# A change to a kernel

A Trainium2 kernel in raw Bass. Each change is traced through the code before it is run; then its result is given, and at the end why.

## The inputs

From the reference program:

~~~python
kernel_name = 'mk_xattn_ffn_d1_seqx_r4_cf50e4'
~~~

The reference program's inputs, by name, type and shape:

~~~text
x: float32 [2, 1024, 256]
ctx_1024: float32 [2, 77, 256]
mask_1xSxS2_ff0: float32 [1, 1024, 77]
L0_xattn_kernel_q: float32 [256, 256]
L0_xattn_bias_q: float32 [256]
L0_xattn_kernel_k: float32 [256, 256]
L0_xattn_bias_k: float32 [256]
L0_xattn_kernel_v: float32 [256, 256]
L0_xattn_bias_v: float32 [256]
L0_ffn_gate_w: float32 [256, 32]
L0_ffn_shared_gate_w: float32 [256, 512]
L0_ffn_shared_up_w: float32 [256, 512]
L0_ffn_shared_down_w: float32 [512, 256]
L0_ffn_routed_gate_w: float32 [32, 256, 512]
L0_ffn_routed_up_w: float32 [32, 256, 512]
L0_ffn_routed_down_w: float32 [32, 512, 256]
~~~

## The kernel

This version passes the check below. Parts that the changes do not touch are left out, as marked.

~~~python
from contextlib import ExitStack
import concourse.bass as bass
from concourse import mybir
ALU = mybir.AluOpType
ACT = mybir.ActivationFunctionType
AX = mybir.AxisListType
F32 = mybir.dt.float32
BF16 = mybir.dt.bfloat16
I32 = mybir.dt.int32
U32 = mybir.dt.uint32
P = 128
def build_cross_attention_moe(nc, x, ctx_in, mask, wq, bq, wk, bk, wv, bv, gate_w,
                              sh_gate_w, sh_up_w, sh_down_w, ex_gate_w, ex_up_w, ex_down_w, out):
    B, S, D = x.shape
    KV = ctx_in.shape[1]
    NE = gate_w.shape[1]
    FF = sh_gate_w.shape[1]
    T = B * S
    NT = T // P
    NTB = S // P
    NU = NT // 2
    KD = D // P
    KF = FF // P
    GT = 512
    NG = T // GT
    HALVES = 2
    LW = P // HALVES
    MAX_CHUNKS = NE + (T - NE) // LW
    MAX_PAIRS = (MAX_CHUNKS + 1) // 2
    FH, DH = FF // HALVES, D // HALVES
    RING = 8
    SORTED_RING = 4
    EPS = 1e-5
    SCALE = float(D) ** -0.5
    LOG_LW = LW.bit_length() - 1
# ... lines 36 to 39 left out
    sorted_rows = nc.dram_tensor("sorted_rows", [T, D], F32, kind="Internal").ap()
    sorted_t = sorted_rows.rearrange("(i p) d -> p i d", p=P)
    slot_rows = nc.dram_tensor("slot_rows", [2 * MAX_PAIRS * LW, D], F32, kind="Internal").ap()
    slot_c = slot_rows.rearrange("(c t) (a d) -> c a t d", t=LW, a=HALVES)
    with ExitStack() as st:
        def sb(name, shape, dt=F32):
            return st.enter_context(nc.sbuf_tensor(name, shape, dt))
        def sem(name):
            return st.enter_context(nc.semaphore(name))
        bank = [st.enter_context(nc.psum_tensor(f"bank{i}", [P, 512], F32)) for i in range(8)]
        ident = sb("ident", [P, P])
        before = sb("before", [P, P], BF16)
# ... lines 52 to 60 left out
        def carve(parts, *shape):
            n = 1
            for s_ in shape:
                n *= s_
            a = taken[0]
            taken[0] += n
            assert taken[0] <= 2 * KF * GT
            view = h_place[0:parts, a:a + n]
            if len(shape) == 2:
                view = view.rearrange("p (a b) -> p a b", a=shape[0])
            return view
        h_s = h_place[:].rearrange("p (g m t) -> p g m t", g=2, m=KF)
# ... lines 73 to 88 left out
        x1 = sb("x1", [P, NT, D])
        xs_flat = sb("xs_flat", [P, KD * (T + LW)])
        xn = xs_flat[:, 0:NT * D].rearrange("p (i d) -> p i d", i=NT)
# ... lines 92 to 109 left out
        xnT = sb("xnT", [P, KD, T])
# ... lines 111 to 113 left out
        half_tanh = sb("half_tanh", [P, NT])
        score = sb("score", [P, NT])
# ... lines 116 to 135 left out
        shg = sb("shg", [P, KD, FF])
        shu = sb("shu", [P, KD, FF])
        shd = sb("shd", [P, KF, D])
# ... lines 139 to 153 left out
        shared_in = sem("shared_in")
# ... lines 155 to 179 left out
        x1_ready = sem("x1_ready")
        ln2_stats = sem("ln2_stats")
        rstd2_ready = sem("rstd2_ready")
        xn2_ready = sem("xn2_ready")
        tE = sem("tE")
        xnT_ready = sem("xnT_ready")
        gate_ready = sem("gate_ready")
        top_ready = sem("top_ready")
        tanh_ready = sem("tanh_ready")
        xs_ready = sem("xs_ready")
        onehot_ready = sem("onehot_ready")
        ranks_ready = sem("ranks_ready")
        pos_ready = sem("pos_ready")
        slot_ready = sem("slot_ready")
        begin_done = sem("begin_done")
        tX = sem("tX")
        xsT_ready = sem("xsT_ready")
        table_ready = sem("table_ready")
        sh_gu = sem("sh_gu")
        sh_silu = sem("sh_silu")
        sh_h = sem("sh_h")
        sh_down = sem("sh_down")
        residual_ready = sem("residual_ready")
        x_ready = sem("x_ready")
        g_done = sem("g_done")
        u_done = sem("u_done")
        silu_done = sem("silu_done")
        h_ready = sem("h_ready")
        hT_done = sem("hT_done")
        hT_ready = sem("hT_ready")
        down_done = sem("down_done")
        y_ready = sem("y_ready")
        sum_ready = sem("sum_ready")
        pool_waited = sem("pool_waited")
        PARTS = "p (t n) -> p t n"
        FLAT = "p a b -> p (a b)"
        FREE1, FREE2, FREE_H = 1, 2, 4
        def pair_count(eng):
            return eng.value_load(pair_n[0:1, 0:1], min_val=NE // 2, max_val=MAX_PAIRS)
        block = st.enter_context(nc.Block())
        @block.sync
        def _(sp):
            def load_expert(e, s):
                sp.dma_start(ring_gu[:, s, 0], ex_gate_w[bass.ds(e, 1)].rearrange("a (k p) f -> p (a k) f", p=P)).then_inc(gu_in[s], 16)
                sp.dma_start(ring_gu[:, s, 1], ex_up_w[bass.ds(e, 1)].rearrange("a (k p) f -> p (a k) f", p=P)).then_inc(gu_in[s], 16)
                sp.dma_start(ring_d[:, s], ex_down_w[bass.ds(e, 1)].rearrange("a (m p) d -> p (a m) d", p=P)).then_inc(d_in[s], 16)
            sp.dma_start(x1[:, 0:4], x_t[:, 0:4]).then_inc(x_in[0], 16)
            sp.dma_start(ctx_sb, ctx_in.rearrange("b k d -> k b d")).then_inc(ctx_w_in, 16)
            for dst, src in ((wk_sb, wk), (wq_sb, wq), (wv_sb, wv)):
                sp.dma_start(dst, src.rearrange("(k p) d -> p k d", p=P)).then_inc(ctx_w_in, 16)
            for dst, src in ((bq_row, bq), (bk_row, bk), (bv_row, bv)):
                sp.dma_start(dst[:], src.rearrange("(a d) -> a d", a=1)).then_inc(ctx_w_in, 16)
            sp.dma_start(mask_sb, mask[0].rearrange("(i p) k -> p i k", p=P)).then_inc(mask_in, 16)
            for g in range(1, 4):
                sp.dma_start(x1[:, 4 * g:4 * g + 4], x_t[:, 4 * g:4 * g + 4]).then_inc(x_in[g], 16)
            sp.dma_start(gate_sb[:], gate_w.rearrange("(k p) e -> p k e", p=P)).then_inc(gate_in, 16)
            sp.dma_start(shg[:], sh_gate_w.rearrange("(k p) f -> p k f", p=P)).then_inc(shared_in, 16)
            sp.dma_start(shu[:], sh_up_w.rearrange("(k p) f -> p k f", p=P)).then_inc(shared_in, 16)
            sp.dma_start(shd[:], sh_down_w.rearrange("(m p) d -> p m d", p=P)).then_inc(shared_in, 16)
            for s in range(RING):
                load_expert(s, s)
            sp.wait_ge(scattered, 16 * NT)
            sp.wait_ge(slot_ready, 2)
            for u in range(NU):
                b = u % SORTED_RING
                if u >= SORTED_RING:
                    sp.wait_ge(tX, u - SORTED_RING + 1)
                sp.dma_start(sorted_pair[b], sorted_t[:, 2 * u:2 * u + 2]).then_inc(sorted_in[b], 16)
            sp.wait_ge(table_ready, 2)
            with sp.Fori(0, NE // RING - 1) as it:
                for s in range(RING):
                    e = RING * it + s
                    end = sp.value_load(chunk_end[0:1, bass.ds(e, 1)], min_val=1, max_val=MAX_CHUNKS)
                    sp.wait_ge(down_done, HALVES * end)
                    load_expert(e + RING, s)
            for u in range(NU):
                sp.wait_ge(sum_ready, u + 1)
                sp.dma_start(out_t[:, 2 * u:2 * u + 2], x1[:, 2 * u:2 * u + 2]).then_inc(out_done, 16)
            sp.wait_ge(out_done, 16 * NU)
        @block.gpsimd
        def _(pool):
            steps = [0]
            def step(ins):
                steps[0] += 1
                ins.then_inc(pool_step, 1)
                pool.wait_ge(pool_step, steps[0])
            g_ = nc.gpsimd
            step(g_.memset(ident[:], 0.0))
            g_.affine_select(out=ident[:], in_=ident[:], compare_op=ALU.not_equal, fill=1.0, base=0,
                             pattern=[[-1, P]], channel_multiplier=1).then_inc(consts, 1)
            g_.memset(ones_row[:], 1.0).then_inc(consts, 1)
            g_.memset(power[:], -0.5).then_inc(consts, 1)
            step(g_.memset(zeros[:], 0.0))
            g_.dma_start(slot_rows[NE * LW:].rearrange("(p r) d -> p r d", p=P),
                         zeros[:].to_broadcast([P, (2 * MAX_PAIRS - NE) * LW // P, D])).then_inc(zeros_out, 16)
            pool.wait_ge(consts, 3)
            for g in range(4):
                a = 4 * g
                pool.wait_ge(ln1_stats, 4 * g + 4)
                step(g_.tensor_scalar(var1[:, a:a + 4], mv1[:, a:a + 4, 1], EPS, None, ALU.add))
                step(g_.tensor_tensor(rstd1[:, a:a + 4], var1[:, a:a + 4], power[:, 0:4], ALU.pow))
                step(g_.tensor_tensor(shift1[:, a:a + 4], mv1[:, a:a + 4, 0], rstd1[:, a:a + 4], ALU.mult))
                g_.tensor_scalar(shift1[:, a:a + 4], shift1[:, a:a + 4], -1.0, None, ALU.mult).then_inc(rstd1_ready, 1)
            g_.memset(ones_bf[:], 1.0).then_inc(consts, 1)
            step(g_.memset(before[:], 0.0))
            g_.affine_select(out=before[:], in_=before[:], compare_op=ALU.is_ge, fill=1.0, base=0,
                             pattern=[[-1, P]], channel_multiplier=1).then_inc(consts, 1)
            g_.iota(iota_row[:], pattern=[[1, P]], base=0, channel_multiplier=0,
                    allow_small_or_imprecise_dtypes=True).then_inc(consts, 1)
            g_.iota(iota_p[:], pattern=[[0, 1]], base=0, channel_multiplier=1,
                    allow_small_or_imprecise_dtypes=True).then_inc(consts, 1)
            g_.memset(ones_scan[:], 1.0).then_inc(consts, 1)
            def rstd_2(u):
                a = 2 * u
                pool.wait_ge(ln2_stats, 2 * u + 2)
                step(g_.tensor_scalar(var2[:, a:a + 2], mv2[:, a:a + 2, 1], EPS, None, ALU.add))
                g_.tensor_tensor(rstd2[:, a:a + 2], var2[:, a:a + 2], power[:, 0:2], ALU.pow).then_inc(rstd2_ready, 1)
            def scaled(u):
                a = 2 * u
                pool.wait_ge(tanh_ready, u + 1)
                step(g_.tensor_scalar(score[:, a:a + 2], half_tanh[:, a:a + 2], 0.5, 0.5, ALU.mult, ALU.add))
                pool.wait_ge(tE, u + 1)
                for i in (a, a + 1):
                    g_.tensor_scalar(xn[:, i], xn[:, i], score[:, i:i + 1], None, ALU.mult).then_inc(xs_ready, 1)
            for t in range(4, NU + 7):
                if 0 <= t - 7 < NU:
                    scaled(t - 7)
                if 0 <= t - 4 < NU:
                    rstd_2(t - 4)
            pool.wait_ge(xs_ready, NT)
            pool.wait_ge(pos_ready, 1)
            for i in range(NT):
                g_.indirect_dma_start(
                    out=sorted_rows, out_offset=bass.IndirectOffsetOnAxis(ap=pos[:, i:i + 1], axis=0),
                    in_=xn[:, i, :], in_offset=None).then_inc(scattered, 16)
            pool.wait_ge(scattered, 16 * NT)
            g_.memset(xsT[:, :, T:T + LW], 0.0).then_inc(xsT_ready, 1)
            pool.wait_ge(table_ready, 2)
            pairs = pair_count(pool)
            for q in (0, 1):
                pool.wait_ge(y_stored[q], 16 * pairs)
            pool.sem_inc(pool_waited, 1)
            for i in range(NT):
                g_.indirect_dma_start(
                    out=y_t[:, i, :], out_offset=None, in_=slot_rows,
                    in_offset=bass.IndirectOffsetOnAxis(ap=slot_i[:, i:i + 1], axis=0)).then_inc(y_in[i // 2], 16)
        @block.vector
        def _(dve):
            v = nc.vector
            steps = [0]
            def step(ins):
                steps[0] += 1
                ins.then_inc(dve_step, 1)
                dve.wait_ge(dve_step, steps[0])
            def layer_stats(u, stats, mv, done):
                a = 2 * u
                steps[0] += 1
                v.bn_stats(stats[:, a], x1[:, a]).then_inc(dve_step, 1)
                step(v.bn_stats(stats[:, a + 1], x1[:, a + 1]))
                for i in (a, a + 1):
                    v.bn_aggr(mv[:, i], stats[:, i]).then_inc(done, 1)
            def stage_mask(u):
                a = 2 * u
                dve.wait_ge(logits_ready, u + 1)
                c = 2 * (u % 3)
                if u >= 3:
                    dve.wait_ge(tP, u - 2)
                step(v.tensor_tensor(probs[:, c:c + 2], bank[1][:, 0:2 * KV].rearrange(PARTS, t=2),
                                     mask_b[:, a // NTB, a % NTB:a % NTB + 2], ALU.add))
                v.tensor_reduce(nmax[:, a:a + 2], probs[:, c:c + 2], AX.X, ALU.max, negate=True).then_inc(s_ready, 1)
            def stage_x1(u):
                a = 2 * u
                dve.wait_ge(p_ready, 2 * u + 2)
                step(v.reciprocal(rsum[:, a:a + 2], psum_p[:, a:a + 2]))
                dve.wait_ge(av_ready, u + 1)
                dve.wait_ge(xn_ready, 2 * u + 2)
                for j in (0, 1):
                    v.scalar_tensor_tensor(out=x1[:, a + j], in0=bank[3][:, j * D:(j + 1) * D],
                                           scalar=rsum[:, a + j:a + j + 1], in1=x1[:, a + j],
                                           op0=ALU.mult, op1=ALU.add).then_inc(x1_ready, 1)
                dve.wait_ge(x1_ready, 2 * u + 2)
                layer_stats(u, stats2, mv2, ln2_stats)
            def stage_xn2(u):
                a = 2 * u
                dve.wait_ge(rstd2_ready, u + 1)
                dve.wait_ge(tA, u + 1)
                for i in (a, a + 1):
                    v.tensor_scalar(xn[:, i], x1[:, i], mv2[:, i, 0:1], rstd2[:, i:i + 1],
                                    ALU.subtract, ALU.mult).then_inc(xn2_ready, 1)
            def stage_top(u):
                a = 2 * u
                dve.wait_ge(gate_ready, u + 1)
                for j in (0, 1):
                    g = bank[5][:, j * NE:(j + 1) * NE]
                    step(v.max(top8[:, a + j], g))
                    v.max_index(idx8[:, a + j], top8[:, a + j], g).then_inc(top_ready, 1)
            for u in (0, 1):
                dve.wait_ge(x_in[0], 16)
                layer_stats(u, stats1, mv1, ln1_stats)
            dve.wait_ge(prep_pe, 1)
            v.tensor_copy(ctxT.rearrange("p k n -> p (k n)"), bank[6][:, 0:KD * B * KV]).then_inc(prep_dve, 1)
            dve.wait_ge(prep_pe, 4)
            v.tensor_copy(kT.rearrange("p k n -> p (k n)"), bank[5][:, 0:KD * B * KV]).then_inc(prep_dve, 1)
            for u in range(2, 4):
                dve.wait_ge(x_in[u // 2], 16)
                layer_stats(u, stats1, mv1, ln1_stats)
            dve.wait_ge(prep_pe, 6)
            step(v.tensor_scalar(bias_k[:], bank[1][:, 0:B * KV], SCALE, None, ALU.mult))
            dve.wait_ge(mask_in, 16)
            for b in range(B):
                v.tensor_tensor(mask_b[:, b], mask_sb,
                                bias_k[:, b * KV:(b + 1) * KV].rearrange("p (a k) -> p a k", a=1).to_broadcast([P, NTB, KV]),
                                ALU.add).then_inc(prep_dve, 1)
            for u in range(4, NU):
                dve.wait_ge(x_in[u // 2], 16)
                layer_stats(u, stats1, mv1, ln1_stats)
            dve.wait_ge(prep_dve, 4)
            for t in range(2, NU + 6):
                if 0 <= t - 5 < NU:
                    stage_xn2(t - 5)
                if 0 <= t - 4 < NU:
                    stage_x1(t - 4)
                if 0 <= t - 6 < NU:
                    stage_top(t - 6)
                if 0 <= t - 2 < NU:
                    stage_mask(t - 2)
            dve.wait_ge(top_ready, NT)
            dve.wait_ge(consts, 8)
            step(v.tensor_copy(expert_f[:], idx8[:, :, 0]))
            v.tensor_tensor(onehot[:], iota_row[:, 0:NE].rearrange("p (a e) -> p a e", a=1).to_broadcast([P, NT, NE]),
                            expert_f[:].rearrange("p (i a) -> p i a", a=1).to_broadcast([P, NT, NE]),
                            ALU.is_equal).then_inc(onehot_ready, 1)
            dve.wait_ge(onehot_ready, 1)
            dve.wait_ge(ranks_ready, 1)
            step(v.tensor_copy(tot, bank[7][:].rearrange("p (i e) -> p e i", e=NE)))
            step(v.tensor_tensor_scan(first.rearrange(FLAT), ones_scan[:], tot.rearrange(FLAT), 0.0,
                                      ALU.mult, ALU.add))
            step(v.tensor_tensor(first, first, tot, ALU.subtract))
            step(v.tensor_tensor(place, bank[6][:].rearrange("p (i e) -> p i e", e=NE),
                                 first.rearrange("p e i -> p i e"), ALU.add))
            step(v.tensor_tensor(place, place, onehot[:], ALU.mult))
            step(v.tensor_reduce(pos_f[:], place, AX.X, ALU.add))
            v.tensor_copy(pos[:], pos_f[:]).then_inc(pos_ready, 1)
# ... lines 423 to 427 left out
            steps[0] += 1
            v.tensor_tensor_scan(chunk_cum[:], ones_scan[:, 0:NE], chunk_f[:], 0.0, ALU.mult, ALU.add).then_inc(dve_step, 1)
            step(v.scalar_tensor_tensor(out=padding[:], in0=chunk_f[:], scalar=float(LW), in1=count_f[:],
                                        op0=ALU.mult, op1=ALU.subtract))
# ... lines 432 to 437 left out
            v.tensor_copy(slot_i[:], slot_f[:]).then_inc(slot_ready, 1)
            step(v.tensor_scalar(done_before[:], chunk_cum[:], iota_p[:], None, ALU.is_le))
            step(v.tensor_tensor(done_before[:], done_before[:], padding[:], ALU.mult))
            step(v.tensor_reduce(begin_f[:], done_before[:], AX.X, ALU.add))
            v.scalar_tensor_tensor(out=begin_f[:], in0=iota_p[:], scalar=float(LW), in1=begin_f[:],
                                   op0=ALU.mult, op1=ALU.subtract).then_inc(slot_ready, 1)
            step(v.tensor_scalar(pair_f[:, 0:1], chunk_cum[0:1, NE - 1:NE], 1.0, None, ALU.add))
            step(v.tensor_copy(pair_n[:, 0:1], pair_f[:, 0:1]))
            step(v.tensor_scalar(pair_n[:, 0:1], pair_n[:, 0:1], 1, None, ALU.arith_shift_right))
            step(v.tensor_copy(pair_f[:, 0:1], pair_n[:, 0:1]))
            step(v.scalar_tensor_tensor(out=pair_f[:, 1:2], in0=pair_f[:, 0:1], scalar=2.0, in1=chunk_cum[0:1, NE - 1:NE],
                                        op0=ALU.mult, op1=ALU.subtract))
            step(v.tensor_copy(pair_n[:, 1:2], pair_f[:, 1:2]))
            v.tensor_copy(chunk_end[:], chunk_cum[0:1]).then_inc(table_ready, 1)
            v.tensor_tensor(chunk_first[:], chunk_cum[0:1], chunk_f[0:1], ALU.subtract).then_inc(table_ready, 1)
            with dve.Fori(0, NG // 2) as it:
                def shared_h(g2, m):
                    n = KF * g2 + m
                    dve.wait_ge(sh_silu, 2 * KF * it + n + 1)
                    v.tensor_tensor(h_s[:, g2, m], h_s[:, g2, m], bank[2 + n % 2][:], ALU.mult).then_inc(sh_h, 1)
                def shared_residual(w):
                    dve.wait_ge(sh_down, 4 * it + w + 1 + FREE_H)
                    rows = x1[:, bass.ds(2 * (4 * it + w), 2)]
                    v.tensor_tensor(rows, bank[4 + w % 2][:].rearrange(PARTS, t=2), rows, ALU.add).then_inc(residual_ready, 1)
                for m in range(KF):
                    shared_h(0, m)
                shared_h(1, 0)
                shared_h(1, 1)
                shared_residual(0)
                shared_residual(1)
                shared_h(1, 2)
                shared_h(1, 3)
                shared_residual(2)
                shared_residual(3)
            dve.wait_ge(begin_done, 1)
            step(v.tensor_scalar(begin[:], bank[0][0:1, 0:P], float(T), None, ALU.min))
            def take_x(c):
                col = dve.value_load(begin[0:1, bass.ds(c, 1)], min_val=0, max_val=T)
                dve.wait_ge(u_done, HALVES * c)
                v.tensor_copy(x_c, xsT[:, :, bass.ds(col, LW)]).then_inc(x_ready, 1)
            def gated(c):
                dve.wait_ge(silu_done, c + 1)
                dve.wait_ge(u_done, HALVES * (c + 1))
                v.tensor_tensor(h_r, h_r, bank[1][:, 0:FH], ALU.mult).then_inc(h_ready, 1)
            def take_y(c, q, n_stored):
                dve.wait_ge(down_done, HALVES * (c + 1))
                if n_stored is not None:
                    dve.wait_ge(y_stored[q], 16 * n_stored)
                v.tensor_copy(y_c[:, q], bank[4][:, 0:DH]).then_inc(y_ready, 1)
            dve.wait_ge(xsT_ready, NU + 1)
            pairs = pair_count(dve)
# ... lines 489 to 502 left out
            dve.wait_ge(y_stored[0], 16 * pairs)
            v.tensor_copy(y_c[:, 1], bank[4][:, 0:DH]).then_inc(y_ready, 1)
            for u in range(NU):
                dve.wait_ge(y_in[u], 32)
                v.tensor_tensor(x1[:, 2 * u:2 * u + 2], x1[:, 2 * u:2 * u + 2], y_t[:, 2 * u:2 * u + 2], ALU.add).then_inc(sum_ready, 1)
        @block.scalar
        def _(act):
            a_ = nc.scalar
            act.wait_ge(prep_pe, 2)
            a_.copy(wqT.rearrange("p k n -> p (k n)"), bank[7][:]).then_inc(prep_act, 1)
            act.wait_ge(prep_pe, 3)
            a_.copy(bq_wide.rearrange("p k n -> p (k n)"), bank[4][:, 0:KD * P]).then_inc(prep_act, 1)
            def normalise(u):
                act.wait_ge(rstd1_ready, u // 2 + 1)
                for i in (0, 1):
                    n = 2 * u + i
                    a_.activation(xn[:, n], x1[:, n], ACT.Identity, bias=shift1[:, n:n + 1],
                                  scale=rstd1[:, n:n + 1]).then_inc(xn_ready, 1)
            def keep_normT(u):
                act.wait_ge(tA, u + 1)
                if u >= 2:
                    act.wait_ge(logits_ready, u - 1)
                a_.copy(pairT[:, u % 2].rearrange("p j k c -> p (j k c)"), bank[0][:]).then_inc(pairT_ready, 1)
            def exponentials(u):
                act.wait_ge(s_ready, u + 1)
                for i in (2 * u, 2 * u + 1):
                    p_i = probs[:, 2 * (u % 3) + i % 2]
                    a_.activation(p_i, p_i, ACT.Exp, bias=nmax[:, i:i + 1],
                                  accum_out=psum_p[:, i:i + 1]).then_inc(p_ready, 1)
            def keep_probsT(u):
                act.wait_ge(tP, u + 1)
                if u >= 2:
                    act.wait_ge(av_ready, u - 1)
                a_.copy(pT[:, u % 2].rearrange("p j c -> p (j c)"), bank[2][0:KV, 0:2 * P]).then_inc(pT_ready, 1)
            def keep_norm2T(u):
                act.wait_ge(tE, u + 1)
                a_.copy(xnT[:, :, 2 * P * u:2 * P * (u + 1)].rearrange("p k (j c) -> p j k c", j=2),
                        bank[4][:].rearrange("p (j k c) -> p j k c", j=2, k=KD)).then_inc(xnT_ready, 1)
            def top_tanh(u):
                act.wait_ge(top_ready, 2 * u + 2)
                a_.activation(half_tanh[:, 2 * u:2 * u + 2], top8[:, 2 * u:2 * u + 2, 0], ACT.Tanh,
                              scale=0.5).then_inc(tanh_ready, 1)
            normalise(0)
            act.wait_ge(prep_pe, 5)
            a_.copy(v_sb[:].rearrange("p k n -> p (k n)"), bank[3][0:KV, 0:B * D]).then_inc(prep_act, 1)
            act.wait_ge(prep_pe, 7)
            a_.mul(qk[:].rearrange("p k n -> p (k n)"), bank[2][:, 0:KD * B * KV], SCALE).then_inc(prep_act, 1)
            for t in range(1, NU + 8):
                if 0 <= t - 3 < NU:
                    exponentials(t - 3)
                if t < NU:
                    normalise(t)
                if 0 <= t - 1 < NU:
                    keep_normT(t - 1)
                if 0 <= t - 5 < NU:
                    keep_norm2T(t - 5)
                if 0 <= t - 3 < NU:
                    keep_probsT(t - 3)
                if 0 <= t - 7 < NU:
                    top_tanh(t - 7)
            with act.Fori(0, NG // 2) as it:
                for n in range(2 * KF):
                    act.wait_ge(sh_gu, 2 * KF * it + n + 1)
                    if n % KF == 0:
                        act.wait_ge(sh_down, 4 * it + 2 * (n // KF) - 4 + 2 + FREE_H)
                    a_.activation(h_s[:, n // KF, n % KF], bank[n % 2][:], ACT.Silu).then_inc(sh_silu, 1)
            act.wait_ge(xsT_ready, 1)
            for u in range(NU):
                act.wait_ge(tX, u + 1)
                a_.copy(xsT[:, :, 2 * P * u:2 * P * (u + 1)].rearrange("p k (j c) -> p j k c", j=2),
                        bank[6 + u % 2][:].rearrange("p (j k c) -> p j k c", j=2, k=KD)).then_inc(xsT_ready, 1)
            def silu(c):
                act.wait_ge(g_done, HALVES * (c + 1))
                act.wait_ge(hT_done, c)
                a_.activation(h_r, bank[0][:, 0:FH], ACT.Silu).then_inc(silu_done, 1)
            def keep_hT(c):
                act.wait_ge(hT_done, c + 1)
                act.wait_ge(down_done, HALVES * c)
                a_.copy(hT.rearrange(FLAT), bank[3][:, 0:FH]).then_inc(hT_ready, 1)
            def store_y(c, q):
                act.wait_ge(y_ready, c + 1 + FREE1)
                act.dma_start(slot_c[bass.ds(c, 1)].rearrange("c a t d -> (c a) t d"), y_c[:, q]).then_inc(y_stored[q], 16)
            act.wait_ge(table_ready, 2)
            pairs = pair_count(act)
            silu(0)
            keep_hT(0)
            silu(1)
            keep_hT(1)
            act.wait_ge(zeros_out, 16)
            store_y(0, 0)
            with act.Fori(1, pairs) as p:
                silu(2 * p)
                keep_hT(2 * p)
                store_y(2 * p - 1, 1)
                silu(2 * p + 1)
                keep_hT(2 * p + 1)
                store_y(2 * p, 0)
            last = pairs * 2 - 1
            act.wait_ge(y_ready, 2 * pairs + FREE1)
            act.dma_start(slot_c[bass.ds(last, 1)].rearrange("c a t d -> (c a) t d"), y_c[:, 1]).then_inc(y_stored[1], 16)
        @block.tensor
        def _(pe):
            te = nc.tensor
            for s_, n in ((sh_h, FREE2), (sh_down, FREE_H), (y_ready, FREE1)):
                pe.sem_inc(s_, n)
            pe.wait_ge(consts, 3)
            pe.wait_ge(ctx_w_in, 16 * 7)
            for k in range(KD):
                for b in range(B):
                    c = (k * B + b) * KV
                    ins = te.transpose(bank[6][:, c:c + KV], ctx_sb[:, b, k * P:(k + 1) * P], ident[0:KV, 0:KV])
            ins.then_inc(prep_pe, 1)
            for dk in range(KD):
                for ik in range(KD):
                    ins = te.transpose(bank[7][:, dk * D + ik * P:dk * D + (ik + 1) * P],
                                       wq_sb[:, ik, dk * P:(dk + 1) * P], ident[:])
            ins.then_inc(prep_pe, 1)
            for dk in range(KD):
                ins = te.matmul(bank[4][:, dk * P:(dk + 1) * P], bq_row[:, dk * P:(dk + 1) * P],
                                ones_row[:, 0:P], start=True, stop=True)
            ins.then_inc(prep_pe, 1)
# ... lines 624 to 645 left out
            ins.then_inc(prep_pe, 1)
            def transpose_pair(dst, src, a, done):
                for j in (0, 1):
                    for k in range(KD):
                        c = (j * KD + k) * P
                        ins = te.transpose(dst[:, c:c + P], src[:, a + j, k * P:(k + 1) * P], ident[:])
                ins.then_inc(done, 1)
            def norm_transposes(u):
                pe.wait_ge(xn_ready, 2 * u + 2)
                if u:
                    pe.wait_ge(pairT_ready, u)
                transpose_pair(bank[0], xn, 2 * u, tA)
            def logits(u):
                pe.wait_ge(pairT_ready, u + 1)
                if u:
                    pe.wait_ge(s_ready, u)
                b = 2 * u // NTB
                for j in (0, 1):
                    for k in range(KD):
                        ins = te.matmul(bank[1][:, j * KV:(j + 1) * KV], pairT[:, u % 2, j, k],
                                        qk[:, k, b * KV:(b + 1) * KV], start=(k == 0), stop=(k == KD - 1))
                ins.then_inc(logits_ready, 1)
            def probs_transposes(u):
                pe.wait_ge(p_ready, 2 * u + 2)
                if u:
                    pe.wait_ge(pT_ready, u)
                for j in (0, 1):
                    ins = te.transpose(bank[2][0:KV, j * P:(j + 1) * P], probs[:, 2 * (u % 3) + j], ident[:])
                ins.then_inc(tP, 1)
            def attend(u):
                pe.wait_ge(pT_ready, u + 1)
                if u:
                    pe.wait_ge(x1_ready, 2 * u)
                for j in (0, 1):
                    ins = te.matmul(bank[3][:, j * D:(j + 1) * D], pT[:, u % 2, j], v_sb[:, 2 * u // NTB],
                                    start=True, stop=True)
                ins.then_inc(av_ready, 1)
            def norm2_transposes(u):
                pe.wait_ge(xn2_ready, 2 * u + 2)
                if u:
                    pe.wait_ge(xnT_ready, u)
                transpose_pair(bank[4], xn, 2 * u, tE)
            def gates(u):
                pe.wait_ge(xnT_ready, u + 1)
                if u:
                    pe.wait_ge(top_ready, 2 * u)
                for j in (0, 1):
                    for k in range(KD):
                        ins = te.matmul(bank[5][:, j * NE:(j + 1) * NE], xnT[:, k, (2 * u + j) * P:(2 * u + j + 1) * P],
                                        gate_sb[:, k], start=(k == 0), stop=(k == KD - 1))
                ins.then_inc(gate_ready, 1)
            pe.wait_ge(prep_act, 4)
            pe.wait_ge(prep_dve, 4)
            pe.wait_ge(gate_in, 16)
            for t in range(1, NU + 6):
                if 0 <= t - 4 < NU:
                    attend(t - 4)
                if 0 <= t - 6 < NU:
                    gates(t - 6)
                if 0 <= t - 2 < NU:
                    logits(t - 2)
                if 0 <= t - 1 < NU:
                    norm_transposes(t - 1)
                if 0 <= t - 5 < NU:
                    norm2_transposes(t - 5)
                if 0 <= t - 3 < NU:
                    probs_transposes(t - 3)
            pe.wait_ge(onehot_ready, 1)
            pe.wait_ge(consts, 8)
            te.matmul(bank[6][:], before[:], onehot[:].rearrange("p i e -> p (i e)"), start=True, stop=True)
            te.matmul(bank[7][:], ones_bf[:], onehot[:].rearrange("p i e -> p (i e)"), start=True, stop=True).then_inc(ranks_ready, 1)
            pe.wait_ge(shared_in, 48)
            with pe.Fori(0, NG // 2) as it:
                def shared_up(g2, m):
                    n = KF * g2 + m
                    pe.wait_ge(sh_h, 2 * KF * it + n - 2 + 1 + FREE2)
                    tok = bass.ds((2 * it + g2) * GT, GT)
                    for w, b in ((shg, 0), (shu, 2)):
                        for k in range(KD):
                            ins = te.matmul(bank[b + n % 2][:], w[:, k, m * P:(m + 1) * P], xnT[:, k, tok],
                                            start=(k == 0), stop=(k == KD - 1))
                    ins.then_inc(sh_gu, 1)
                def shared_down(g2):
                    pe.wait_ge(sh_h, 2 * KF * it + KF * (g2 + 1) + FREE2)
                    for w in (2 * g2, 2 * g2 + 1):
                        if w >= 2:
                            pe.wait_ge(residual_ready, 4 * it + w - 1)
                        else:
                            pe.wait_ge(residual_ready, 4 * it)
                        for j in (0, 1):
                            c = (2 * (w - 2 * g2) + j) * P
                            for m in range(KF):
                                ins = te.matmul(bank[4 + w % 2][:, j * D:(j + 1) * D], h_s[:, g2, m, c:c + P],
                                                shd[:, m], start=(m == 0), stop=(m == KF - 1))
                        ins.then_inc(sh_down, 1)
                for m in range(KF):
                    shared_up(0, m)
                shared_up(1, 0)
                shared_up(1, 1)
                shared_down(0)
                shared_up(1, 2)
                shared_up(1, 3)
                shared_down(1)
            pe.wait_ge(residual_ready, NU)
            pe.wait_ge(slot_ready, 2)
            te.matmul(bank[0][0:1, 0:P], begin_f[:], ident[:], start=True, stop=True).then_inc(begin_done, 1)
            for u in range(NU):
                b = u % SORTED_RING
                pe.wait_ge(sorted_in[b], 16 * (u // SORTED_RING + 1))
                if u >= 2:
                    pe.wait_ge(xsT_ready, u)
                transpose_pair(bank[6 + u % 2], sorted_pair[b], 0, tX)
            def gate_up(c, s):
                pe.wait_ge(x_ready, c + 1)
                for w, done in ((0, g_done), (1, u_done)):
                    for k in range(KD):
                        for a in range(HALVES):
                            ins = te.matmul(bank[w][a * LW:(a + 1) * LW, 0:FH], x_c[:, k],
                                            ring_gu[:, s, w, k, a * FH:(a + 1) * FH],
                                            start=(k == 0), stop=(k == KD - 1))
                            if k == KD - 1:
                                ins.then_inc(done, 1)
            def down_of(n, s):
                pe.wait_ge(hT_ready, n)
                pe.wait_ge(y_ready, n)
                for m in range(KF):
                    mh, mp = m // (KF // HALVES), m % (KF // HALVES)
                    for a in range(HALVES):
                        ins = te.matmul(bank[4][a * LW:(a + 1) * LW, 0:DH], hT[:, mp, mh * LW:(mh + 1) * LW],
                                        ring_d[:, s, m, a * DH:(a + 1) * DH],
                                        start=(m == 0), stop=(m == KF - 1))
                        if m == KF - 1:
                            ins.then_inc(down_done, 1)
            def h_transposes(c):
                pe.wait_ge(h_ready, c + 1)
                for m in range(KF // HALVES):
                    ins = te.transpose(bank[3][:, m * P:(m + 1) * P], h_r[:, m * P:(m + 1) * P], ident[:])
                ins.then_inc(hT_done, 1)
            pe.wait_ge(table_ready, 2)
            with pe.Fori(0, NE // RING) as it:
                for s in range(RING):
                    e = RING * it + s
                    if s == 0:
                        c0 = pe.value_load(chunk_first[0:1, bass.ds(e, 1)], min_val=0, max_val=MAX_CHUNKS - 1)
                    pe.wait_ge(gu_in[s], 32 * it + 32)
                    gate_up(c0, s)
                    end = pe.value_load(chunk_end[0:1, bass.ds(e, 1)], min_val=1, max_val=MAX_CHUNKS)
                    if s:
                        down_of(c0, s - 1)
                    else:
                        with pe.If(it > 0):
                            down_of(c0, RING - 1)
                    pe.wait_ge(d_in[s], 16 * it + 16)
                    h_transposes(c0)
                    with pe.If(c0 + 1 < end):
# ... lines 801 to 815 left out
_INS = ["x", "ctx_1024", "mask_1xSxS2_ff0", "L0_xattn_kernel_q", "L0_xattn_bias_q", "L0_xattn_kernel_k",
# ... lines 817 to 819 left out
def kernel(**inputs):
# ... lines 821 to 826 left out
    for name in _INS:
        a = _np.ascontiguousarray(inputs[name])
        arrays[f"in_{name}_dram"] = a
        args.append(nc.dram_tensor(f"in_{name}_dram", a.shape, _mybir.dt.from_np(a.dtype), kind="ExternalInput").ap())
    shape = inputs["x"].shape
    args.append(nc.dram_tensor("out_0_dram", shape, _mybir.dt.float32, kind="ExternalOutput").ap())
# ... lines 833 to 836 left out
~~~

## The check

Each version is built for the chip and then run in the instruction-level simulator with its race detector on. The run must end, and the outputs must be finite and agree with the reference within bounds. A version can fail by a data race, a semaphore race, a deadlock, NaN or inf, wrong values, a read of memory that it has not written, or a refusal by the build. The simulator fills memory that was never written with NaN and refuses most reads of bytes that still belong to an earlier tile. The race detector takes semaphore waits and drains, with what follows from them, as order. Queue order serves between TensorE's matmuls and transposes, except in the row-tile case below; on another engine it does not order a compute instruction's write after an earlier compute instruction's read, whatever the distance. It also counts as data races, when nothing orders them, two engines on one PSUM bank and 32-partition quadrant, reads included; two matmuls from different row tiles of one tiling mode into one bank and quadrant; and two Pool instructions in which different Q7 cores both read or both write the same 16 partitions, the cores being counted from each operand's start partition. A wait on an engine's compute instruction covers its earlier compute instructions. Most reads of SBUF or PSUM bytes last written under another tensor's name are refused, padding included.

## Change 1, to the kernel above

~~~diff
--- before.py
+++ after.py
@@ -186,6 +186,7 @@
         gate_ready = sem("gate_ready")
         top_ready = sem("top_ready")
         tanh_ready = sem("tanh_ready")
+        score_ready = sem("score_ready")
         xs_ready = sem("xs_ready")
         onehot_ready = sem("onehot_ready")
         ranks_ready = sem("ranks_ready")
@@ -196,7 +197,7 @@
         xsT_ready = sem("xsT_ready")
         table_ready = sem("table_ready")
         sh_gu = sem("sh_gu")
-        sh_silu = sem("sh_silu")
+        sh_tanh = sem("sh_tanh")
         sh_h = sem("sh_h")
         sh_down = sem("sh_down")
         residual_ready = sem("residual_ready")
@@ -213,7 +214,10 @@
         pool_waited = sem("pool_waited")
         PARTS = "p (t n) -> p t n"
         FLAT = "p a b -> p (a b)"
-        FREE1, FREE2, FREE_H = 1, 2, 4
+        FREE1 = 1
+        EARLY_PARTS = {7: (0,), 8: (1,), 9: (2,), 10: (3, 4), 11: (5,), 12: (6,), 13: (7,)}
+        def shared_banks(n):
+            return (bank[6], bank[7]) if n < 2 * KF else (bank[n % 2], bank[2 + n % 2])
         def pair_count(eng):
             return eng.value_load(pair_n[0:1, 0:1], min_val=NE // 2, max_val=MAX_PAIRS)
         block = st.enter_context(nc.Block())
@@ -294,18 +298,15 @@
                 pool.wait_ge(ln2_stats, 2 * u + 2)
                 step(g_.tensor_scalar(var2[:, a:a + 2], mv2[:, a:a + 2, 1], EPS, None, ALU.add))
                 g_.tensor_tensor(rstd2[:, a:a + 2], var2[:, a:a + 2], power[:, 0:2], ALU.pow).then_inc(rstd2_ready, 1)
-            def scaled(u):
+            def scores(u):
                 a = 2 * u
                 pool.wait_ge(tanh_ready, u + 1)
-                step(g_.tensor_scalar(score[:, a:a + 2], half_tanh[:, a:a + 2], 0.5, 0.5, ALU.mult, ALU.add))
-                pool.wait_ge(tE, u + 1)
-                for i in (a, a + 1):
-                    g_.tensor_scalar(xn[:, i], xn[:, i], score[:, i:i + 1], None, ALU.mult).then_inc(xs_ready, 1)
+                g_.tensor_scalar(score[:, a:a + 2], half_tanh[:, a:a + 2], 0.5, 0.5, ALU.mult, ALU.add).then_inc(score_ready, 1)
             for t in range(4, NU + 7):
-                if 0 <= t - 7 < NU:
-                    scaled(t - 7)
                 if 0 <= t - 4 < NU:
                     rstd_2(t - 4)
+                if 0 <= t - 7 < NU:
+                    scores(t - 7)
             pool.wait_ge(xs_ready, NT)
             pool.wait_ge(pos_ready, 1)
             for i in range(NT):
@@ -373,6 +374,16 @@
                     g = bank[5][:, j * NE:(j + 1) * NE]
                     step(v.max(top8[:, a + j], g))
                     v.max_index(idx8[:, a + j], top8[:, a + j], g).then_inc(top_ready, 1)
+            def shared_h(n):
+                h = h_s[:, n // KF % 2, n % KF]
+                g, u = shared_banks(n)
+                dve.wait_ge(sh_tanh, n + 1)
+                step(v.scalar_tensor_tensor(out=h, in0=h, scalar=1.0, in1=g[:], op0=ALU.add, op1=ALU.mult))
+                v.scalar_tensor_tensor(out=h, in0=h, scalar=0.5, in1=u[:], op0=ALU.mult, op1=ALU.mult).then_inc(sh_h, 1)
+            def shared_residual(w):
+                dve.wait_ge(sh_down, w + 1)
+                rows = x1[:, 2 * w:2 * w + 2]
+                v.tensor_tensor(rows, bank[4 + w % 2][:].rearrange(PARTS, t=2), rows, ALU.add).then_inc(residual_ready, 1)
             for u in (0, 1):
                 dve.wait_ge(x_in[0], 16)
                 layer_stats(u, stats1, mv1, ln1_stats)
@@ -394,15 +405,17 @@
                 dve.wait_ge(x_in[u // 2], 16)
                 layer_stats(u, stats1, mv1, ln1_stats)
             dve.wait_ge(prep_dve, 4)
-            for t in range(2, NU + 6):
-                if 0 <= t - 5 < NU:
-                    stage_xn2(t - 5)
+            for t in range(2, NU + 7):
                 if 0 <= t - 4 < NU:
                     stage_x1(t - 4)
                 if 0 <= t - 6 < NU:
                     stage_top(t - 6)
                 if 0 <= t - 2 < NU:
                     stage_mask(t - 2)
+                if 0 <= t - 4 < NU:
+                    stage_xn2(t - 4)
+                for n in EARLY_PARTS.get(t, ()):
+                    shared_h(n)
             dve.wait_ge(top_ready, NT)
             dve.wait_ge(consts, 8)
             step(v.tensor_copy(expert_f[:], idx8[:, :, 0]))
@@ -450,25 +463,16 @@
             step(v.tensor_copy(pair_n[:, 1:2], pair_f[:, 1:2]))
             v.tensor_copy(chunk_end[:], chunk_cum[0:1]).then_inc(table_ready, 1)
             v.tensor_tensor(chunk_first[:], chunk_cum[0:1], chunk_f[0:1], ALU.subtract).then_inc(table_ready, 1)
-            with dve.Fori(0, NG // 2) as it:
-                def shared_h(g2, m):
-                    n = KF * g2 + m
-                    dve.wait_ge(sh_silu, 2 * KF * it + n + 1)
-                    v.tensor_tensor(h_s[:, g2, m], h_s[:, g2, m], bank[2 + n % 2][:], ALU.mult).then_inc(sh_h, 1)
-                def shared_residual(w):
-                    dve.wait_ge(sh_down, 4 * it + w + 1 + FREE_H)
-                    rows = x1[:, bass.ds(2 * (4 * it + w), 2)]
-                    v.tensor_tensor(rows, bank[4 + w % 2][:].rearrange(PARTS, t=2), rows, ALU.add).then_inc(residual_ready, 1)
-                for m in range(KF):
-                    shared_h(0, m)
-                shared_h(1, 0)
-                shared_h(1, 1)
-                shared_residual(0)
-                shared_residual(1)
-                shared_h(1, 2)
-                shared_h(1, 3)
-                shared_residual(2)
-                shared_residual(3)
+            shared_residual(0)
+            shared_residual(1)
+            for n in range(2 * KF, 3 * KF):
+                shared_h(n)
+            shared_residual(2)
+            shared_residual(3)
+            for n in range(3 * KF, 4 * KF):
+                shared_h(n)
+            for w in range(4, NU):
+                shared_residual(w)
             dve.wait_ge(begin_done, 1)
             step(v.tensor_scalar(begin[:], bank[0][0:1, 0:P], float(T), None, ALU.min))
             def take_x(c):
@@ -547,25 +551,35 @@
             a_.copy(v_sb[:].rearrange("p k n -> p (k n)"), bank[3][0:KV, 0:B * D]).then_inc(prep_act, 1)
             act.wait_ge(prep_pe, 7)
             a_.mul(qk[:].rearrange("p k n -> p (k n)"), bank[2][:, 0:KD * B * KV], SCALE).then_inc(prep_act, 1)
+            def scaled(u):
+                act.wait_ge(score_ready, u + 1)
+                act.wait_ge(tE, u + 1)
+                for n in (2 * u, 2 * u + 1):
+                    a_.activation(xn[:, n], xn[:, n], ACT.Copy, scale=score[:, n:n + 1]).then_inc(xs_ready, 1)
+            def shared_tanh(n):
+                act.wait_ge(sh_gu, n + 1)
+                if n % KF == 0 and n >= 2 * KF:
+                    act.wait_ge(sh_down, 2 * (n // KF - 2) + 2)
+                a_.activation(h_s[:, n // KF % 2, n % KF], shared_banks(n)[0][:], ACT.Tanh, scale=0.5).then_inc(sh_tanh, 1)
             for t in range(1, NU + 8):
                 if 0 <= t - 3 < NU:
                     exponentials(t - 3)
+                if 0 <= t - 5 < NU:
+                    keep_norm2T(t - 5)
+                if 0 <= t - 1 < NU:
+                    keep_normT(t - 1)
                 if t < NU:
                     normalise(t)
-                if 0 <= t - 1 < NU:
-                    keep_normT(t - 1)
-                if 0 <= t - 5 < NU:
-                    keep_norm2T(t - 5)
                 if 0 <= t - 3 < NU:
                     keep_probsT(t - 3)
+                if 0 <= t - 8 < NU:
+                    scaled(t - 8)
                 if 0 <= t - 7 < NU:
                     top_tanh(t - 7)
-            with act.Fori(0, NG // 2) as it:
-                for n in range(2 * KF):
-                    act.wait_ge(sh_gu, 2 * KF * it + n + 1)
-                    if n % KF == 0:
-                        act.wait_ge(sh_down, 4 * it + 2 * (n // KF) - 4 + 2 + FREE_H)
-                    a_.activation(h_s[:, n // KF, n % KF], bank[n % 2][:], ACT.Silu).then_inc(sh_silu, 1)
+                for n in EARLY_PARTS.get(t, ()):
+                    shared_tanh(n)
+            for n in range(2 * KF, 4 * KF):
+                shared_tanh(n)
             act.wait_ge(xsT_ready, 1)
             for u in range(NU):
                 act.wait_ge(tX, u + 1)
@@ -603,8 +617,7 @@
         @block.tensor
         def _(pe):
             te = nc.tensor
-            for s_, n in ((sh_h, FREE2), (sh_down, FREE_H), (y_ready, FREE1)):
-                pe.sem_inc(s_, n)
+            pe.sem_inc(y_ready, FREE1)
             pe.wait_ge(consts, 3)
             pe.wait_ge(ctx_w_in, 16 * 7)
             for k in range(KD):
@@ -697,55 +710,59 @@
             pe.wait_ge(prep_act, 4)
             pe.wait_ge(prep_dve, 4)
             pe.wait_ge(gate_in, 16)
-            for t in range(1, NU + 6):
+            def shared_up(n):
+                g, m = n // KF, n % KF
+                if 1 <= n < 2 * KF:
+                    pe.wait_ge(sh_h, n)
+                elif n >= 2 * KF + 2:
+                    pe.wait_ge(sh_h, n - 1)
+                pe.wait_ge(xnT_ready, 2 * g + 2)
+                for w, dst in zip((shg, shu), shared_banks(n)):
+                    for k in range(KD):
+                        ins = te.matmul(dst[:], w[:, k, m * P:(m + 1) * P], xnT[:, k, g * GT:(g + 1) * GT],
+                                        start=(k == 0), stop=(k == KD - 1))
+                ins.then_inc(sh_gu, 1)
+            def shared_down(g):
+                pe.wait_ge(sh_h, KF * (g + 1))
+                for w in (2 * g, 2 * g + 1):
+                    if w >= 2:
+                        pe.wait_ge(residual_ready, w - 1)
+                    for j in (0, 1):
+                        c = (2 * (w % 2) + j) * P
+                        for m in range(KF):
+                            ins = te.matmul(bank[4 + w % 2][:, j * D:(j + 1) * D], h_s[:, g % 2, m, c:c + P],
+                                            shd[:, m], start=(m == 0), stop=(m == KF - 1))
+                    ins.then_inc(sh_down, 1)
+            for t in range(1, NU + 7):
                 if 0 <= t - 4 < NU:
                     attend(t - 4)
+                if t == min(EARLY_PARTS):
+                    pe.wait_ge(shared_in, 48)
+                if 0 <= t - 5 < NU:
+                    norm2_transposes(t - 5)
+                if 0 <= t - 2 < NU:
+                    logits(t - 2)
                 if 0 <= t - 6 < NU:
                     gates(t - 6)
-                if 0 <= t - 2 < NU:
-                    logits(t - 2)
                 if 0 <= t - 1 < NU:
                     norm_transposes(t - 1)
-                if 0 <= t - 5 < NU:
-                    norm2_transposes(t - 5)
                 if 0 <= t - 3 < NU:
                     probs_transposes(t - 3)
+                for n in EARLY_PARTS.get(t, ()):
+                    shared_up(n)
             pe.wait_ge(onehot_ready, 1)
+            pe.wait_ge(sh_h, 2 * KF)
             pe.wait_ge(consts, 8)
             te.matmul(bank[6][:], before[:], onehot[:].rearrange("p i e -> p (i e)"), start=True, stop=True)
             te.matmul(bank[7][:], ones_bf[:], onehot[:].rearrange("p i e -> p (i e)"), start=True, stop=True).then_inc(ranks_ready, 1)
-            pe.wait_ge(shared_in, 48)
-            with pe.Fori(0, NG // 2) as it:
-                def shared_up(g2, m):
-                    n = KF * g2 + m
-                    pe.wait_ge(sh_h, 2 * KF * it + n - 2 + 1 + FREE2)
-                    tok = bass.ds((2 * it + g2) * GT, GT)
-                    for w, b in ((shg, 0), (shu, 2)):
-                        for k in range(KD):
-                            ins = te.matmul(bank[b + n % 2][:], w[:, k, m * P:(m + 1) * P], xnT[:, k, tok],
-                                            start=(k == 0), stop=(k == KD - 1))
-                    ins.then_inc(sh_gu, 1)
-                def shared_down(g2):
-                    pe.wait_ge(sh_h, 2 * KF * it + KF * (g2 + 1) + FREE2)
-                    for w in (2 * g2, 2 * g2 + 1):
-                        if w >= 2:
-                            pe.wait_ge(residual_ready, 4 * it + w - 1)
-                        else:
-                            pe.wait_ge(residual_ready, 4 * it)
-                        for j in (0, 1):
-                            c = (2 * (w - 2 * g2) + j) * P
-                            for m in range(KF):
-                                ins = te.matmul(bank[4 + w % 2][:, j * D:(j + 1) * D], h_s[:, g2, m, c:c + P],
-                                                shd[:, m], start=(m == 0), stop=(m == KF - 1))
-                        ins.then_inc(sh_down, 1)
-                for m in range(KF):
-                    shared_up(0, m)
-                shared_up(1, 0)
-                shared_up(1, 1)
-                shared_down(0)
-                shared_up(1, 2)
-                shared_up(1, 3)
-                shared_down(1)
+            shared_down(0)
+            for n in range(2 * KF, 3 * KF):
+                shared_up(n)
+            shared_down(1)
+            for n in range(3 * KF, 4 * KF):
+                shared_up(n)
+            shared_down(2)
+            shared_down(3)
             pe.wait_ge(residual_ready, NU)
             pe.wait_ge(slot_ready, 2)
             te.matmul(bank[0][0:1, 0:P], begin_f[:], ident[:], start=True, stop=True).then_inc(begin_done, 1)
~~~

### Trace

1. Diff, in order.
 - Semaphores: `score_ready` is added and `sh_silu` becomes `sh_tanh`. `FREE2` and `FREE_H` go. `EARLY_PARTS` maps t 7..13 to parts 0..7, and `shared_banks` gives banks 6/7 for n<8, else n%2 and 2+n%2.
 - Pool: `scaled` becomes `scores` (writes `score`), placed after `rstd_2`.
 - DVE: static `shared_h(n)` and `shared_residual(w)`. `stage_xn2` moves from t-5 to t-4, after `stage_mask`. The Fori is replaced.
 - ACT: `scaled` now writes `xn`. `shared_tanh` writes `h_s`. The stages are reordered and the Fori is removed.
 - PE: the credits on `sh_h` and `sh_down` are gone. `shared_up` and `shared_down` are static, the stages are reordered, and `wait_ge(sh_h, 2 * KF)` precedes the rank matmuls.

2. Shapes. Four x loads of four tiles give NT=16, NU=8, T=2048 and NG=4. `bank[7]` holds `dk * D + ik * P` in 512 columns, so D=256 and KD=2. Parts (1,2) and (1,3) in the old loop give KF=4. So n runs 0..15 and w runs 0..7. `[P, 512]` fp32 fills one bank.

3. Arithmetic. ACT gives tanh(g/2). The first DVE op gives (tanh+1)·g, and the second multiplies by 0.5 and u. That is g·sigmoid(g)·u, the old SiLU product. Each DVE op has one PSUM tensor input, which the Trainium skill's PSUM page allows. `step` puts a wait between the two ops, so the in-place `h` is read after it lands.

4. Is anything cyclic at loop trip t? PE starts with `attend(t-4)`, needing `pT_ready` t-3 (ACT, t-1) and x1(t-5) (DVE, t-1). `norm2_transposes(t-5)` needs xn2(t-5), which DVE now does at t-1, and keep_norm2T(t-6), which ACT does at t-1. `logits(t-2)` needs keep_normT(t-2) and mask(t-3), both t-1. `gates(t-6)` needs `xnT_ready` t-5 and top(t-7), both t-1. `norm_transposes(t-1)` needs normalise(t-1), from ACT t-1. Only `probs_transposes(t-3)` needs ACT of the same t, its first stage `exponentials(t-3)`, fed by DVE t-1. No cycle through PE.

5. ACT at t: keep_norm2T(t-5) and keep_normT(t-1) wait for PE of t, ahead of probs_transposes, and exp(t-3) has already run. First trip t=1: keep_normT(0) needs tA 1, from normalise(0), issued before the loop. Closed.

6. Pool and the earlier xn2. DVE t: xn2(t-4) needs `rstd2_ready` t-3. Pool must first pass scores(t-8), needing `tanh_ready` t-7, from ACT t-1. ACT t-1's scaled(t-9) needs scores(t-9), Pool t-2. At t=11, xn2(7) needs scores(3), hence top_tanh(3) at ACT t=10, hence top(3) at DVE t=9. Last: scores(7) in Pool t=14 uses top_tanh(7) in ACT t=14, and scaled(7) runs at ACT t=15, inside `range(1, NU + 8)`. `xs_ready` reaches 16. Progress holds.

7. Early parts. Part 0 at t=7 waits `xnT_ready` 2, reached at t=6, and `shared_in` 48 from unconditional SP loads. Part 4 at t=10 waits `xnT_ready` 4, from keep_norm2T(3) at t=8. Two parts at t=10: PE issues up(3), then up(4) waits `sh_h` 4. DVE supplies shared_h(3) after tanh(3), and neither needs up(4). Last, up(7) at t=13 waits `sh_h` 7.

8. Banks 6 and 7. Setup reads end before `prep_dve` 4 and `prep_act` 4, both awaited by PE. up(n+1) waits for both DVE reads of part n. ACT's bank read precedes DVE's through `sh_tanh`. `sh_gu` is on the last matmul, and matmuls complete in order, so both banks are complete. The rank matmuls wait `sh_h` 8. No conflict.

9. Late parts. Part 8 uses banks 0/2 and part 9 uses 1/3. Bank 0's last ACT read is covered by `pairT_ready` 8 in logits(7), and bank 2's by `pT_ready` 8 in attend(7). DVE's reads of 1 and 3 are covered by `onehot_ready` 1. Part 10 waits `sh_h` 9, so part 8 was consumed; part 12 waits 11; part 15 waits 14. Later, bank 0 for `begin_f` follows `sh_h` 16 and `residual_ready` 8.

10. Does tanh(8) overwrite `h_s` half 0 too early? It waits `sh_down` 2, meaning w=0 and w=1 are complete. tanh(12) waits 4. down(2) waits `sh_h` 12 and down(3) waits 16, so they read finished parts.

11. Post-loop deadlock? PE down(0) needs no residual. DVE residual(0),(1) need `sh_down` 1,2. up(10) waits h(8), which follows them. down(1): w=2 waits residual 1 and w=3 waits 2. up(14) waits `sh_h` 13, after residual(2),(3), which need `sh_down` 4, already issued. w=4 waits 3, w=7 waits 6. Everything advances. Banks 4/5 first use: xnT_ready 8 in gates(7) frees bank 4; `onehot_ready` follows top(7), freeing bank 5.

12. Token indices: c=(2(w%2)+j)·128 plus group g·512 equals (2w+j)·128, matching rows 2w and 2w+1 of `x1`. The `x1` write follows the xn2 reads through `xn2_ready`, then `sh_down`.

13. `xn`: DVE's earlier write waits `tA` u+1. ACT's scaled waits `tE` u+1 (PE has read, and xn2 precedes that) and `score_ready`. The Pool-issued indirect DMA waits `xs_ready` 16. `xn` and `score` are SBUF; ScalarE takes a [P,1] scale operand.

14. `h_s` overlays `h_place`, and is now live from t=7. Visible setup readers of possible carved views (weights, mask) finish before `prep_act`/`prep_dve` totals that PE awaits before `sh_gu`. Could `probs`, `tot`, `first` or `place` lie there? Allocation lines are left out. `carve` reshapes two dimensions at most, so `pairT` and `mask_b` do not fit its form. In the passing kernel, SiLU 0 and 1 were unordered with DVE's rank arithmetic, so that scratch was not in the first two parts. SP's `wait_ge(slot_ready, 2)` ahead of the `sorted_pair` loads is consistent with scratch in those buffers. No overlap is shown, though this stays open.

15. Semaphores: `sh_h`, `sh_tanh` and `sh_down` each have one incrementing engine, and their counts only rise; the removed credits match the new bare counts. The forecast is a pass. The riskiest access is the early write of `h_s` by `shared_tanh(0)` at t=7; its visible order closes through `act.wait_ge(sh_gu, n + 1)` behind PE's `prep_dve` and `prep_act` waits. The residual risk is the unseen layout of `h_place`.

Verdict before the run: it passes the check (chance of passing: 80 in 100).

### Result

The version passed the check.

## Why change 1 passed

A near version failed with a data race:

~~~text
RaceCondition: Single-core race (core 0)
READ(xs_flat) without proper synchronization with prior op WRITE(xs_flat) which is Activation instruction #91, but this READ is only synchronized with Activation instructions through #90.
Prior Instruction I-1343 : ACT Activation wait:S[tE]>=8 out=[dt.float32@xs_flat_set+3584:[[4224, 128], [1, 256]]] in=[dt.float32@xs_flat_set+3584:[[4224, 128], [1, 256]], 0, dt.float32@score_set+14:[[16, 128], [1, 1]], 0] func=ActivationFunctionType.Copy  update:S[xs_ready]++1
[cut]
~~~

From that version to this one:

~~~diff
--- before.py
+++ after.py
@@ -579,5 +579,4 @@
                 for n in EARLY_PARTS.get(t, ()):
                     shared_tanh(n)
-            scaled(NU - 1)
             for n in range(2 * KF, 4 * KF):
                 shared_tanh(n)
~~~

The easiest place to break is the rescaling of `xn`, which this change moves from Pool to ACT. `for t in range(1, NU + 8)` ends at t=15, where `if 0 <= t - 8 < NU` still issues `scaled(7)`. That gives two increments for each of eight pairs, 16 in all, which is exactly what `pool.wait_ge(xs_ready, NT)` asks. The `indirect_dma_start` calls that read `xn[:, i, :]` stand behind that wait.

The near version had one more `scaled(NU - 1)` after the loop. Its first activation writes tile 14 again: 14 × 256 = 3584, the offset in the message, with `score_set+14` and `S[tE]>=8`. A count of 16 is already met by the loop's own calls, so it covers ACT only through the loop's write of tile 15. #91 is the loop's own write of tile 14, and nothing orders the extra call's in-place read after it: that call's waits cover ACT only through #90, `top_tanh(7)`. The message is cut before the reader; by these counts it is the extra call's activation, reading tile 14.

The rule, off TensorE: a read is synchronised only with the instructions that its engine's waits and drains, with what follows from them, cover. The counts come from the code. The extra call would also multiply tiles 14 and 15 by `score` twice; that effect on values is not shown by a run.

On a chip. No chip run of this version is shown, and a pass in the simulator leaves that open.

The trace in hindsight. The forecast was right. Steps 6 and 13 decide it: `scaled(7)` runs at t=15, `xs_ready` reaches 16, and the indirect DMA waits for 16. The recounts in steps 7 to 11 hold.

Step 4 says "Only `probs_transposes(t-3)` needs ACT of the same t". That is false at t=10, where `shared_up(4)` waits `sh_h` 4 and so needs `shared_tanh(3)` of that trip; step 7 states this correctly.

Step 14 says that `pairT` and `mask_b` "do not fit its form". False: for any shape that is not two long, `carve` returns a flat view, which a caller can rearrange, as is done with `h_place` itself for `h_s`. That step rested on left-out lines. The pass settles its doubt about the `h_place` overlay for the simulator only.

To carry over. When a pipelined stage moves to another engine, count its calls over the whole loop, any call after the loop included, and compare the total increments with the consumer's wait. A surplus call after the loop can write after the wait is already met.
